# A change to a kernel

A Trainium2 kernel in raw Bass. Each change is traced through the code before it is run; then its result is given, and at the end why.

## The inputs

From the reference program:

~~~python
kernel_name = 'mk_gnn_ffn_d1_gnn_r32_0107b0'
~~~

The reference program's inputs, by name, type and shape:

~~~text
x: float32 [625, 256]
src: int32 [20000]
dst: int32 [20000]
L0_gnn_W0: float32 [512, 256]
L0_gnn_b0: float32 [256]
L0_gnn_W1: float32 [512, 256]
L0_gnn_b1: float32 [256]
L0_gnn_W2: float32 [512, 256]
L0_gnn_b2: float32 [256]
L0_gnn_Wf: float32 [1024, 256]
L0_gnn_bf: float32 [256]
L0_ffn_Wg: float32 [256, 8]
L0_ffn_bg: float32 [8]
L0_ffn_W1: float32 [8, 256, 512]
L0_ffn_b1: float32 [8, 512]
L0_ffn_W2: float32 [8, 512, 256]
L0_ffn_b2: float32 [8, 256]
~~~

## The kernel

This version passes the check below. Parts that the changes do not touch are left out, as marked.

~~~python
import concourse.bass as bass
from concourse import mybir
from contextlib import ExitStack
import numpy as np
NODES = 625
EDGES = 20000
D = 256
LEVELS = 3
EXPERTS = 8
HID = 512
EPS = 1e-5
P = 128
NT = -(-NODES // P)
NPAD = NT * P
LAST = NODES - (NT - 1) * P
KC = D // P
HC = HID // P
EP = 125
ET = EDGES // EP
EH = 2
# ... lines 21 to 27 left out
PANES = 4
# ... lines 29 to 38 left out
def chunks_before(u):
    return chunks_of(u)[0][0] if u < UNITS else CHUNKS
def turn_of_chunk(k):
    return 0 if k < UNROLL else 1 + (k - UNROLL) // (2 * UNROLL)
WD = 36
GRING = 2
# ... lines 45 to 51 stand in the diff
WARM_DEGREE, WARM_NORM, WARM_GATE, WARM_ROUTE, WARM_GATHER = 10, 12, 4, 10, 24
MAX_TILES = (2 * NODES + EXPERTS * (P - 1)) // P
MAX_PAIRS = MAX_TILES // 2
SLOT_TILES = 2 * (MAX_PAIRS + 2)
SPARE = NODES
FIXED = -(-2 * NODES // P)
AHEAD = 5
assert FIXED % 4 == 2 and SPARE + P <= NPAD + P
def build(nc, x, src, dst, W, B, Wf, bf, Wg, bg, W1, b1, W2, b2, out):
# ... lines 61 to 64 left out
    AX = mybir.AxisListType
    ds = bass.ds
    ctx = ExitStack()
    with ctx:
        def sb(name, shape, dt, scope=ctx):
            return scope.enter_context(nc.sbuf_tensor(name, shape, dt))
        def sem(name):
            return ctx.enter_context(nc.semaphore(name))
# ... lines 73 to 76 left out
        x_sb = sb("x_sb", [P, NT, D], f32)
        x1_sb = sb("x1_sb", [P, NT, D], f32)
        ident = sb("ident", [P, P], f32)
        ones_sq = sb("ones_sq", [P, P], f32r)
        ones_bf = sb("ones_bf", [P, P], bf16)
# ... lines 82 to 90 left out
        x2_rows = nc.dram_tensor("x2_rows", (NPAD + P, D), f32, kind="Internal").ap()
        count_lo = sb("count_lo", [P, P], i16)
        count_key = sb("count_key", [P, NT, max(TURN_W)], i16)
        gnn = ExitStack()
# ... lines 95 to 115 stand in the diff
        ys_lo = sb("ys_lo", [P, NT, D], f32r, gnn)
        xn = x1_sb
# ... lines 118 to 197 left out
        bank = [ctx.enter_context(nc.psum_tensor(f"bank{i}", [P, 512], f32)) for i in range(2)]
        cnt_ps = ctx.enter_context(nc.psum_tensor("cnt_ps", [P, 1024], f32))
        bank += [cnt_ps[:, 0:512], cnt_ps[:, 512:1024]]
        bank += [ctx.enter_context(nc.psum_tensor("bank4", [P, 512], f32))]
        g_ps = [ctx.enter_context(nc.psum_tensor(f"g_ps{i}", [P, 512], f32)) for i in range(3)]
        def g_tile(t):
            return g_ps[t // 2][:, (t % 2) * D:(t % 2) * D + D]
# ... lines 205 to 212 left out
        consts = sem("consts")
# ... lines 214 to 217 left out
        b_ready = sem("b_ready")
# ... lines 219 to 251 left out
        rstd_rough = sem("rstd_rough")
        newton_done = sem("newton_done")
# ... lines 254 to 261 stand in the diff
        meta_ready = sem("meta_ready")
        a_added = sem("a_added")
# ... lines 264 to 271 stand in the diff
        ys_hi_done = sem("ys_hi_done")
        ys_ready = sem("ys_ready")
        z_done = sem("z_done")
        g_done = sem("g_done")
        x1_ready = sem("x1_ready")
# ... lines 277 to 290 left out
        x_got = [sem(f"x_got{b}") for b in range(FIXED + 2)]
        x_t_done = sem("x_t_done")
        scattered = sem("scattered")
# ... lines 294 to 300 left out
        y_ready = sem("y_ready")
        experts_ready = sem("experts_ready")
# ... lines 303 to 316 stand in the diff
        def xn_bank(i):
            (a, b) = HALVES[Z_OUT[i][0]]
# ... lines 319 to 329 stand in the diff
        def pairs(eng):
            return eng.value_load(pairs_i[0:1, 0:1], min_val=0, max_val=MAX_PAIRS - FIXED // 2)
        def odd_tile(eng):
            return eng.value_load(pairs_i[0:1, 1:2], min_val=0, max_val=1)
        def first_experts(kind):
            _, ids = nc.values_load_multi_w_load_instructions(
# ... lines 336 to 370 left out
        def _(sp):
            def load_weights(l):
                if l < LEVELS:
                    sp.dma_start(w_stage[:, 0:2, :, :],
                                 W[l].rearrange("(h k p) d -> p h k d", h=2, k=KC)).then_inc(w_in[l], 16)
                sp.dma_start(w_stage[:, 2, :, :],
                             Wf[l * D:(l + 1) * D, :].rearrange("(k p) d -> p k d", k=KC)).then_inc(w_in[l], 16)
            sp.dma_start(dst_nat[:], dst.rearrange("(q j e) -> q j e", j=EH, e=EP)).then_inc(dst_in, 16)
            sp.dma_start(src_nat[:], src.rearrange("(q j e) -> q j e", j=EH, e=EP)).then_inc(src_in, 16)
            sp.wait_ge(x_zeroed, 1)
            sp.dma_start(x_sb[:, 0:NT - 1, :], x_rows).then_inc(x_in, 16)
            sp.dma_start(x_sb[0:LAST, NT - 1, :], x[(NT - 1) * P:NODES, :]).then_inc(x_in, 16)
            load_weights(0)
            sp.wait_ge(b_zeroed, 1)
# ... lines 385 to 390 stand in the diff
                sp.dma_start(w1_sb[:, e, :, :], W1[e].rearrange("(k p) h -> p k h", k=KC)).then_inc(ffn_w_in, 16)
                sp.dma_start(w2_sb[:, e, :, :], W2[e].rearrange("(k p) d -> p k d", k=HC)).then_inc(ffn_w_in, 16)
            for l in range(1, LEVELS + 1):
                sp.wait_ge(w_split, l)
                load_weights(l)
            sp.wait_ge(x1_ready, NT)
            sp.dma_start(out[0:(NT - 1) * P, :].rearrange("(t p) d -> p t d", p=P), x1_sb[:, 0:NT - 1, :])\
                .then_inc(x1_stored, 16)
            sp.dma_start(out[(NT - 1) * P:NODES, :], x1_sb[0:LAST, NT - 1, :]).then_inc(x1_stored, 16)
            sp.dma_start(out[SPARE:, :], x1_sb[:, 0, :]).then_inc(x1_stored, 16)
            for e in range(EXPERTS):
# ... lines 402 to 408 stand in the diff
            def chain(ins):
                n[0] += 1
                ins.then_inc(pool_chain, 1)
                pool.wait_ge(pool_chain, n[0])
            pool.memset(x_sb[:, NT - 1, :], 0.0).then_inc(x_zeroed, 1)
            chain(pool.memset(ident[:], 0.0))
            pool.affine_select(out=ident[:], in_=ident[:], compare_op=ALU.not_equal, fill=1.0, base=0,
                               pattern=[[-1, P]], channel_multiplier=1).then_inc(consts, 1)
# ... lines 417 to 426 left out
            last.then_inc(consts, 1)
            pool.memset(ones_bf[:], 1.0).then_inc(consts, 1)
            pool.iota(steps[:], pattern=[[WD, MAX_PASSES]], base=0, channel_multiplier=0,
                      allow_small_or_imprecise_dtypes=True).then_inc(consts, 1)
            pool.memset(a_f[:], 0.0).then_inc(a_zeroed, 1)
            chain(pool.memset(tri_bf[:], 0.0))
# ... lines 433 to 441 stand in the diff
            chain(pool.tensor_tensor(newton[:], newton[:], var_eps[:], ALU.mult))
            chain(pool.tensor_scalar(newton[:], newton[:], -0.5, 1.5, ALU.mult, ALU.add))
            chain(pool.tensor_tensor(rstd[:], rstd[:], newton[:], ALU.mult))
            chain(pool.tensor_tensor(shift[:], mv[:, :, 0], rstd[:], ALU.mult))
# ... lines 446 to 463 stand in the diff
                    parts = [(0, w_stage[:, 1, :, :]), (1, w_stage[:, 0, :, :]), (2, w_stage[:, 2, :, :])]
                for i, part in parts:
                    pool.tensor_copy(w_hi[:, r, :, i * D:(i + 1) * D], part).then_inc(pool_chain, 1)
# ... lines 467 to 478 left out
            lo, hi = span_bc[0:1, 0, :], span_bc[0:1, 1, :]
# ... lines 480 to 527 left out
            more = pairs(pool)
            is_odd = odd_tile(pool)
# ... lines 530 to 538 left out
            with pool.Fori(0, more) as p:
                for h in range(2):
# ... lines 541 to 545 left out
                    pool.wait_ge(get_taken, p * 2 + (h + 1))
                    pool.sem_inc(pool_turn, 1)
# ... lines 548 to 558 stand in the diff
            act.activation(std[:], ident[:, 0:NT], ACT.Sqrt)
            act.activation(a_hi[:, 2:, :], ident[:, 0:1].unsqueeze(2).broadcast_to((P, NT - 2, AW)), ACT.Copy,
                           scale=0.0).then_inc(a_zeroed, 1)
# ... lines 562 to 565 left out
            act.wait_ge(consts, 2)
            act.copy(iota_lo[:], count_lo[:].unsqueeze(2).broadcast_to((P, P, CT))).then_inc(tables, 1)
# ... lines 568 to 576 left out
            def chunk_starts(a):
                _, starts = nc.values_load_multi_w_load_instructions(
                    base_i[0:1, a:a + 8], engines=(mybir.EngineType.Activation,), min_val=0, max_val=NODES - 1,
                    skip_runtime_bounds_check_because="the least of a chunk's node numbers, which are below NODES")
                return starts
            def write_pair(g, a, starts):
                for k in (a, a + 1):
                    act.wait_ge(pane_done, k + 1)
                    if k >= 2:
                        act.wait_ge(a_written, k - 1)
                    act.copy((a_hi, a_f)[k % 2][:, :, ds(starts[k - a], TURN_W[g])],
                             pane(k).rearrange("p (n w) -> p n w", n=NT)).then_inc(a_written, 1)
            def write_chunks(g, a, b):
                for a in range(a, b, 8):
                    starts = chunk_starts(a)
                    for k in range(a, a + 8, 2):
                        write_pair(g, k, starts[k - a:k - a + 2])
# ... lines 594 to 602 left out
            def w_upper(i):
                act.copy(w_hi[:, 0, :, i * D:(i + 1) * D], w_stage[:, (1, 0, 2)[i], :, :]).then_inc(w_hi_done, 1)
            def ht_upper(i):
                (h, c) = Z_OUT[i]
# ... lines 607 to 620 stand in the diff
            xn_row(0)
            starts = chunk_starts(16)
            for j in range(4):
                write_pair(1, 16 + 2 * j, starts[2 * j:2 * j + 2])
# ... lines 625 to 628 left out
            for j in range(4):
                write_pair(2, 24 + 2 * j, starts[2 * j:2 * j + 2])
                if j < 3:
                    w_upper(j)
            key_table(4)
            starts = chunk_starts(32)
# ... lines 635 to 653 stand in the diff
                    act.wait_ge(gen_written, turn * UNROLL + (c + 2))
                    act.wait_ge(gen_done, turn * UNROLL + (c + 1))
                    act.copy(a_f[:, :, ds(start, WD)], gen_pane(c)).then_inc(gen_written, 1)
            act.wait_ge(meta_ready, 1)
            with act.If(general(act) > 0):
                act.sem_inc(gen_written, 2)
                act.wait_ge(gen_ready, 1)
                with act.Fori(0, pass_count(act)) as v:
                    act.wait_ge(gen_base, v + 1)
                    act.sem_inc(pass_begun, 1)
                    with act.Fori(0, TURNS) as g:
# ... lines 665 to 694 stand in the diff
                act.wait_ge(xc_t_ps, i + 1)
                act.copy(xc_t[:, :, i * P:(i + 1) * P],
                         bank[i % 2][:, 0:D].rearrange("p (k s) -> p k s", k=KC)).then_inc(xc_t_ready, 1)
            act.wait_ge(newton_done, 1)
            for t in range(NT):
                act.activation(x2_hi[:, t, :], xc[:, t, :], ACT.Copy, scale=rstd[:, t:t + 1]).then_inc(x2_hi_done, 1)
            for t in range(NT):
                act.activation(x2_f[:, t, :], xc[:, t, :], ACT.Copy, scale=rstd[:, t:t + 1]).then_inc(x2_f_done, 1)
# ... lines 703 to 726 left out
            more = pairs(act)
# ... lines 728 to 736 left out
        def _(dve):
            n = [0]
            def mark(ins):
                n[0] += 1
                ins.then_inc(vec, 1)
            def wait_marked():
                dve.wait_ge(vec, n[0])
            def chain(ins):
                mark(ins)
                wait_marked()
# ... lines 747 to 769 left out
            def relative_keys(t0, c0, c1):
# ... lines 771 to 774 left out
                lo = span_bc[0:EP, 0, c0:c1].unsqueeze(2).unsqueeze(3).broadcast_to((EP, c1 - c0, n_i // EH, EH))
# ... lines 776 to 832 left out
            for i in range(3):
                dve.wait_ge(w_hi_done, i + 1)
                last = dve.tensor_tensor(w_lo[:, 0, :, i * D:(i + 1) * D], w_stage[:, (1, 0, 2)[i], :, :],
                                         w_hi[:, 0, :, i * D:(i + 1) * D].bitcast(f32), ALU.subtract)
# ... lines 837 to 839 left out
            hot_pair(12)
# ... lines 841 to 860 stand in the diff
                dve.wait_ge(a_written, ready)
                for u in range(NT):
                    dve.tensor_tensor(a_hi[:, u, COLS[h]], a_hi[:, u, COLS[h]].bitcast(f32), a_f[:, u, COLS[h]],
                                      ALU.add).then_inc(a_added, 1)
            hot_pair(13)
            hot_pair(14)
            hot_pair(15)
# ... lines 868 to 882 stand in the diff
                                  gen_span[0:EP, 0, :].unsqueeze(2).broadcast_to((EP, UNITS, CT)), ALU.subtract)
# ... lines 884 to 899 left out
            with dve.If(general(dve) > 0):
# ... lines 901 to 919 left out
                with dve.Fori(0, pass_count(dve)) as v:
                    dve.wait_ge(gen_written, v * UNITS + 2)
                    dve.sem_inc(pass_begun, 1)
                    gen_windows()
                    dve.wait_ge(gen_base, v + 1)
                    dve.sem_inc(pass_begun, 1)
                    with dve.Fori(0, TURNS) as g:
                        gen_hot_turn(v * TURNS + g, g)
                    dve.tensor_scalar(gen_span[:, 0, :], gen_span[:, 0, :], float(WD), float(NPAD),
                                      ALU.add, ALU.min).then_inc(gen_moved, 1)
                    dve.wait_ge(gen_moved, v + 1)
# ... lines 931 to 990 stand in the diff
                last = dve.bn_aggr(mv[:, t, :], stats[:, t, :])
            chain(last)
            dve.tensor_scalar(var_eps[:], mv[:, :, 1], EPS, None, ALU.add).then_inc(var_ready, 1)
            for t in range(NT):
                dve.tensor_scalar(xc[:, t, :], x1_sb[:, t, :], mv[:, t, 0:1], None, ALU.subtract).then_inc(xc_ready, 1)
# ... lines 996 to 1106 left out
            more = pairs(dve)
# ... lines 1108 to 1121 left out
        def _(pe):
            def exact3(out_, lhs, rhs, first, last):
                (lh, ll), (rh, rl) = lhs, rhs
                pe.matmul(out_, lh, rh, start=first, stop=False, skip_group_check=True)
                pe.matmul(out_, lh, rl, start=False, stop=False, skip_group_check=True)
                return pe.matmul(out_, ll, rh, start=False, stop=last, skip_group_check=True)
# ... lines 1128 to 1130 left out
            pe.wait_ge(consts, 4)
            pe.wait_ge(span_ready, 1)
            pe.matmul(span_cols(0), ones_sq[0:EQ, :].bitcast(f32), span_diag[:, 0, :], start=True, stop=True)\
                .then_inc(span_ps, 1)
            pe.wait_ge(edge_nat_done, 2)
            for a in (1, 0):
# ... lines 1137 to 1156 stand in the diff
                    pe.wait_ge(hot_made, u + 2)
                for k, i0, n_i in chunks_of(u):
                    if k >= PANES:
                        pe.wait_ge(a_written, k - PANES + 1)
                    for i in range(i0, i0 + n_i):
                        last = pe.matmul(pane(k), hot_lo[:, u % RING, :, i], hot_keys(u)[:, 0, :, i],
                                         start=i == i0, stop=i == i0 + n_i - 1, skip_group_check=True)
                    last.then_inc(pane_done, 1)
# ... lines 1165 to 1181 left out
            for i, (h, c) in enumerate(Z_OUT):
                a, b = HALVES[h]
                for t in range(a // P, b // P):
# ... lines 1185 to 1209 stand in the diff
                    pe.wait_ge(gen_written, turn * UNROLL + (c + 1))
                    if c % GRING == 0:
                        pe.wait_ge(gen_hot, turn * UNROLL + (c + GRING))
                    for i in range(CT):
                        last = pe.matmul(bank[c % 2][:, 0:NT * WD], hot_lo[:, c % GRING, :, i],
# ... lines 1215 to 1217 left out
                    pe.matmul(gen_pane(c), ident[:], a_f[:, :, ds(start, WD)], start=False, stop=True,
                              skip_group_check=True).then_inc(gen_done, 1)
# ... lines 1220 to 1232 left out
            def degrees(ones, a_t):
                for u in range(NT):
                    pe.wait_ge(a_added, NT + u + 1)
                    for cols in parts:
                        last = pe.matmul(cnt_ps[:, cols], ones, a_t[:, u, cols], start=u == 0, stop=u == NT - 1,
                                         skip_group_check=True)
                last.then_inc(cnt_done, 1)
            with pe.If(is_general > 0):
                degrees(ones_sq[:].bitcast(f32), a_f)
# ... lines 1242 to 1334 stand in the diff
                pe.wait_ge(xc_ready, t + 1)
                if t >= 2:
                    pe.wait_ge(xc_t_ready, t - 1)
                for k in range(KC):
                    last = pe.transpose(bank[t % 2][:, k * P:(k + 1) * P], xc[:, t, k * P:(k + 1) * P], ident[:])
# ... lines 1340 to 1342 left out
            for t in range(NT):
                pe.wait_ge(xc_t_ready, t + 1)
                o = bank[4][:, t * EXPERTS:(t + 1) * EXPERTS]
                for k in range(KC):
                    last = pe.matmul(o, xc_t[:, k, t * P:(t + 1) * P], wg_sb[:, k, :], start=k == 0, stop=k == KC - 1,
                                     skip_group_check=True)
# ... lines 1349 to 1352 left out
            pe.matmul(before, tri_bf[:], both_bf[:].rearrange("p t e -> p (t e)"), start=True, stop=False,
                      skip_group_check=True)
# ... lines 1355 to 1357 left out
            for t in range(NT):
                last = pe.matmul(total, ones_bf[:], both_bf[:, t, :], start=False, stop=t == NT - 1,
                                 skip_group_check=True)
# ... lines 1361 to 1415 left out
            more = pairs(pe)
# ... lines 1417 to 1449 left out
~~~

## The check

Each version is built for the chip and then run in the instruction-level simulator with its race detector on. The run must end, and the outputs must be finite and agree with the reference within bounds. A version can fail by a data race, a semaphore race, a deadlock, NaN or inf, wrong values, a read of memory that it has not written, or a refusal by the build. The simulator fills memory that was never written with NaN and refuses most reads of bytes that still belong to an earlier tile.

## Change 1, to the kernel above

~~~diff
--- before.py
+++ after.py
@@ -45,7 +45,6 @@
 AW = NPAD + WD
 MAX_PASSES = -(-NODES // WD)
 LOW = 32
-BR = LOW + LEVELS + 1
 KEY = 1024
 assert 2 * CT * EP < 4096
 assert GRING * NT * WD * CT <= RING * KSLOT
@@ -95,21 +94,22 @@
         w_stage = sb("w_stage", [P, 3, KC, D], f32, gnn)
         w_hi = sb("w_hi", [P, 2, KC, 3 * D], f32r, gnn)
         w_lo = sb("w_lo", [P, 2, KC, 3 * D], f32r, gnn)
-        b_rows = sb("b_rows", [BR, D], f32, gnn)
-        b_split = sb("b_split", [BR, D], f32r, gnn)
-        row_pick = sb("row_pick", [BR, LEVELS + 1, P], f32r, gnn)
+        b_rows = sb("b_rows", [P, D], f32, gnn)
+        b_split = sb("b_split", [P, D], f32r, gnn)
+        row_pick = sb("row_pick", [P, P], f32r, gnn)
+        row_mask = sb("row_mask", [P, LEVELS + 1], f32, gnn)
+        b0_col = sb("b0_col", [P, KC], f32, gnn)
         a_f = sb("a_f", [P, NT, AW], f32, gnn)
         a_hi = sb("a_hi", [P, NT, AW], f32r, gnn)
-        rdeg = sb("rdeg", [P, NPAD], f32, gnn)
         cnt_f = sb("cnt_f", [P, NPAD], f32, gnn)
-        cnt_r = sb("cnt_r", [BR, NPAD], f32r, gnn)
+        cnt_r = sb("cnt_r", [P, NPAD], f32r, gnn)
         diag = sb("diag", [P, NT, P], f32, gnn)
         deg_col = sb("deg_col", [P, NT], f32, gnn)
         rdeg_col = sb("rdeg_col", [P, NT], f32, gnn)
-        b_level = sb("b_level", [BR, LEVELS, D], f32r, gnn)
+        b_level = sb("b_level", [P, LEVELS - 1, D], f32r, gnn)
         ut_hi = sb("ut_hi", [P, KC, NPAD], f32r, gnn)
         ut_lo = sb("ut_lo", [P, KC, NPAD], f32r, gnn)
-        ht_f = sb("ht_f", [P, KC, NPAD], f32, gnn)
+        z0 = sb("z0", [P, KC, NPAD], f32, gnn)
         ht_hi = sb("ht_hi", [P, KC, NPAD], f32r, gnn)
         ht_lo = sb("ht_lo", [P, KC, NPAD], f32r, gnn)
         ys_hi = sb("ys_hi", [P, NT, D], f32r, gnn)
@@ -254,8 +254,11 @@
         xn_ready = sem("xn_ready")
         xn_t_done = sem("xn_t_done")
         ht_hi_done = sem("ht_hi_done")
-        ht_f_done = sem("ht_f_done")
-        h0_copied = sem("h0_copied")
+        own0_ps = sem("own0_ps")
+        own0_ready = sem("own0_ready")
+        own0_scaled = sem("own0_scaled")
+        z0_ready = sem("z0_ready")
+        x_added = sem("x_added")
         g_added = sem("g_added")
         ht_ready = sem("ht_ready")
         a_written = sem("a_written")
@@ -264,8 +267,7 @@
         cnt_done = sem("cnt_done")
         cnt_read = sem("cnt_read")
         rdeg_ready = sem("rdeg_ready")
-        rdeg_ps = sem("rdeg_ps")
-        u0_ready = sem("u0_ready")
+        b0_in = sem("b0_in")
         ut_hi_done = sem("ut_hi_done")
         ut_ready = sem("ut_ready")
         ys_done = sem("ys_done")
@@ -303,14 +305,13 @@
         row_pairs_ready = sem("row_pairs_ready")
         row_ps = sem("row_ps")
         rows_ready = sem("rows_ready")
-        all_scattered = sem("all_scattered")
         pool_turn = sem("pool_turn")
         x1_stored = sem("x1_stored")
+        all_scattered = sem("all_scattered")
         block = ctx.enter_context(nc.Block())
         x_rows = x[0:(NT - 1) * P, :].rearrange("(t p) d -> p t d", p=P)
         HALVES = [(0, 3 * P), (3 * P, NPAD)]
         Z_OUT = [(h, c) for h in range(2) for c in range(KC)]
-        Z_ORDER = (2, 3, 0, 1)
         def part(i):
             (h, c) = Z_OUT[i]
             return slice(*HALVES[h]), c
@@ -319,11 +320,11 @@
             return (bank[2], bank[3], bank[4], g_ps[0])[i][:, 0:b - a]
         def z_bank(i):
             return bank[i][:, 0:HALVES[Z_OUT[i][0]][1] - HALVES[Z_OUT[i][0]][0]]
-        def rdeg_bank(h):
-            return (bank[4][:, 0:HALVES[0][1]], g_ps[2][:, D:2 * D])[h]
-        YS_ORDER = (3, 4, 0, 1, 2)
-        def ys_bank(l, j):
-            return bank[(4, 2, 3)[j % 3] if l == 0 else (4, 0, 1)[j % 3]][:, 0:D]
+        def own0_bank(i):
+            (a, b) = HALVES[Z_OUT[i][0]]
+            return (g_ps[0], bank[4])[i % 2][:, 0:b - a]
+        def ys_bank(l, t):
+            return bank[(4, 2, 3, 2, 3)[t] if l == 0 else (4, 2, 3)[t % 3]][:, 0:D]
         COLS = [slice(0, SPLIT), slice(SPLIT, NPAD)]
         def gather_ps():
             return bank[0].rearrange("p (k s) -> p k s", k=KC)
@@ -385,6 +386,7 @@
             for i, b in enumerate(B + [bf]):
                 for row in (i, LOW + i):
                     sp.dma_start(b_rows[row:row + 1, :], b.unsqueeze(0)).then_inc(small_in, 16)
+            sp.dma_start(b0_col[:], B[0].rearrange("(k p) -> p k", k=KC)).then_inc(b0_in, 16)
             sp.dma_start(wg_sb[:], Wg.rearrange("(k p) e -> p k e", k=KC)).then_inc(ffn_w_in, 16)
             sp.dma_start(bg_bc[:], bg.partition_broadcast(P)).then_inc(ffn_w_in, 16)
             for e in range(EXPERTS):
@@ -402,7 +404,13 @@
                 sp.dma_start(b1_bc[:, e, :], b1[e].partition_broadcast(P)).then_inc(ffn_b_in, 16)
             sp.dma_start(b2_bc[:], b2.rearrange("e d -> (e d)").partition_broadcast(P)
                          .rearrange("p (e d) -> p e d", e=EXPERTS)).then_inc(ffn_b_in, 16)
-            sp.wait_ge(all_scattered, 1)
+            sp.wait_ge(experts_ready, 2)
+            more = pairs(sp)
+            is_odd = odd_tile(sp)
+            for h in range(2):
+                sp.wait_ge(x_got[h], more * 16 + 16)
+            sp.wait_ge(scattered, more * 32 + is_odd * 16 + FIXED * 16)
+            sp.sem_inc(all_scattered, 1)
         @block.gpsimd
         def _(pool):
             n = [0]
@@ -433,9 +441,8 @@
             pool.affine_select(out=tri_bf[:], in_=tri_bf[:], compare_op=ALU.is_ge, fill=1.0, base=0,
                                pattern=[[-1, P]], channel_multiplier=1).then_inc(consts, 1)
             pool.wait_ge(consts, 1)
-            pool.tensor_tensor(row_pick[:], ident[0:BR, 0:LEVELS + 1].unsqueeze(2).broadcast_to((BR, LEVELS + 1, P)),
-                               ident[0:BR, LOW:LOW + LEVELS + 1].unsqueeze(2).broadcast_to((BR, LEVELS + 1, P)),
-                               ALU.add).then_inc(b_ready, 1)
+            chain(pool.tensor_tensor(row_mask[:], ident[:, 0:LEVELS + 1], ident[:, LOW:LOW + LEVELS + 1], ALU.add))
+            pool.tensor_copy(row_pick[:], row_mask[:, LEVELS:].broadcast_to((P, P))).then_inc(b_ready, 1)
             pool.wait_ge(var_ready, 1)
             pool.wait_ge(rstd_rough, 1)
             chain(pool.tensor_tensor(newton[:], rstd[:], rstd[:], ALU.mult))
@@ -446,18 +453,18 @@
             pool.tensor_scalar(shift[:], shift[:], -1.0, None, ALU.mult).then_inc(rstd_ready, 1)
             pool.wait_ge(small_in, 16 * 2 * (LEVELS + 1))
             chain(pool.tensor_copy(b_split[:], b_rows[:]))
-            pool.tensor_tensor(b_split[LOW:, :], b_rows[LOW:, :], b_split[LOW:, :].bitcast(f32), ALU.subtract)\
-                .then_inc(b_ready, 1)
+            pool.tensor_tensor(b_split[LOW:2 * LOW, :], b_rows[LOW:2 * LOW, :], b_split[LOW:2 * LOW, :].bitcast(f32),
+                               ALU.subtract).then_inc(b_ready, 1)
             pool.wait_ge(b_ready, 2)
-            for l in range(LEVELS):
-                pool.tensor_tensor(b_level[:, l, :], b_split[:].bitcast(f32),
-                                   row_pick[:, l, 0:1].bitcast(f32).broadcast_to((BR, D)), ALU.mult).then_inc(b_ready, 1)
-                pool.wait_ge(b_ready, 3 + l)
+            for l in range(1, LEVELS):
+                pool.tensor_tensor(b_level[:, l - 1, :], b_split[:].bitcast(f32),
+                                   row_mask[:, l:l + 1].broadcast_to((P, D)), ALU.mult).then_inc(b_ready, 1)
             def split_weights(l):
                 r = l % 2
                 pool.wait_ge(w_in[l], 32 if l < LEVELS else 16)
                 if l >= 2:
-                    pool.wait_ge(z_done if l - 2 < LEVELS else g_done, 4 * (l - 1))
+                    pool.wait_ge(z_done, 4 * (l - 1))
+                    pool.wait_ge(g_added, l - 1)
                 parts = [(2, w_stage[:, 2, :, :])]
                 if l < LEVELS:
                     chain(pool.tensor_tensor(w_stage[:, 0, :, :], w_stage[:, 0, :, :], w_stage[:, 1, :, :], ALU.subtract))
@@ -548,11 +555,6 @@
                     gather(h, row_get[:, h:h + 1])
             with pool.If(is_odd > 0):
                 late_scatter(more * 2 + FIXED, 0, more * 2 + 1)
-                pool.wait_ge(scattered, more * 32 + (FIXED + 1) * 16)
-            pool.wait_ge(scattered, more * 32 + FIXED * 16)
-            for h in range(2):
-                pool.wait_ge(x_got[h], more * 16 + 16)
-            pool.sem_inc(all_scattered, 1)
         @block.scalar
         def _(act):
             act.wait_ge(consts, 1)
@@ -607,14 +609,17 @@
                 act.wait_ge(xn_t_done, i + 1)
                 a, b = HALVES[h]
                 act.copy(ht_hi[:, c, a:b], xn_bank(i)).then_inc(ht_hi_done, 1)
-                act.copy(ht_f[:, c, a:b], xn_bank(i)).then_inc(h0_copied, 1)
-            def ys_upper(l, j):
-                t = j if l == 0 else YS_ORDER[j]
-                act.wait_ge(ys_done, l * NT + j + 1)
+            def own0_out(i):
+                cols, c = part(i)
+                act.wait_ge(own0_ps, i + 1)
+                act.activation(z0[:, c, cols], own0_bank(i), ACT.Identity, bias=b0_col[:, c:c + 1])\
+                    .then_inc(own0_ready, 1)
+            def ys_upper(l, t):
+                act.wait_ge(ys_done, l * NT + t + 1)
                 if l == 0:
-                    act.copy(ys_hi[:, t, :], ys_bank(l, j)).then_inc(ys_hi_done, 1)
+                    act.copy(ys_hi[:, t, :], ys_bank(l, t)).then_inc(ys_hi_done, 1)
                 else:
-                    act.activation(ys_hi[:, t, :], ys_bank(l, j), ACT.Copy, scale=rdeg_col[:, t:t + 1])\
+                    act.activation(ys_hi[:, t, :], ys_bank(l, t), ACT.Copy, scale=rdeg_col[:, t:t + 1])\
                         .then_inc(ys_hi_done, 1)
             write_chunks(1, 8, 16)
             act.wait_ge(rstd_ready, 1)
@@ -635,19 +640,32 @@
             for j in range(4):
                 write_pair(2, 32 + 2 * j, starts[2 * j:2 * j + 2])
                 ht_upper(j)
-            write_chunks(3, 40, 48)
+            def write_units(g, u):
+                starts = chunk_starts(chunks_before(u))
+                for j in range(2):
+                    write_pair(g, chunks_before(u) + 2 * j, starts[2 * j:2 * j + 2])
+                return starts[4:]
+            def write_rest(g, u, starts):
+                for j in range(2):
+                    write_pair(g, chunks_before(u) + 2 * j, starts[2 * j:2 * j + 2])
+            rest = write_units(3, 24)
+            write_rest(3, 26, rest)
             ys_upper(0, 0)
-            write_chunks(3, 48, 56)
+            rest = write_units(3, 28)
+            act.wait_ge(b0_in, 16)
             ys_upper(0, 1)
-            starts = chunk_starts(56)
-            for j in range(2):
-                write_pair(4, 56 + 2 * j, starts[2 * j:2 * j + 2])
+            own0_out(0)
+            write_rest(3, 30, rest)
             ys_upper(0, 2)
-            for j in range(2, 4):
-                write_pair(4, 56 + 2 * j, starts[2 * j:2 * j + 2])
+            rest = write_units(4, 32)
+            own0_out(1)
             ys_upper(0, 3)
-            write_chunks(4, 64, 72)
+            write_rest(4, 34, rest)
+            own0_out(2)
+            rest = write_units(4, 36)
             ys_upper(0, 4)
+            write_rest(4, 38, rest)
+            own0_out(3)
             def gen_write_turn(turn, g):
                 for c in range(UNROLL):
                     start = gen_start(act, g * UNROLL + c)
@@ -665,30 +683,19 @@
                         gen_write_turn(v * TURNS + g, g)
                 act.drain().then_inc(gen_complete, 1)
             act.wait_ge(cnt_read, 1)
-            act.copy(cnt_r[:], cnt_f[0:BR, :]).then_inc(cnt_read, 1)
-            for i in Z_ORDER:
-                cols, c = part(i)
-                act.wait_ge(u0_ready, c + 1)
-                act.copy(ut_hi[:, c, cols], ht_f[:, c, cols]).then_inc(ut_hi_done, 1)
+            act.copy(cnt_r[:], cnt_f[:]).then_inc(cnt_read, 1)
             for l in range(LEVELS):
-                for j, i in enumerate(Z_ORDER):
+                for i in range(4):
                     cols, c = part(i)
-                    if l == LEVELS - 1:
-                        continue
-                    act.wait_ge(z_done, 4 * l + j + 1)
-                    act.activation(ut_hi[:, c, cols], z_bank(i), ACT.Relu).then_inc(ut_hi_done, 1)
+                    if l == 0:
+                        act.wait_ge(z0_ready, i + 1)
+                    else:
+                        act.wait_ge(z_done, 4 * l + i + 1)
+                    act.activation(ut_hi[:, c, cols], z0[:, c, cols] if l == 0 else z_bank(i), ACT.Relu)\
+                        .then_inc(ut_hi_done, 1)
                 if l < LEVELS - 1:
-                    for j in range(NT):
-                        ys_upper(l + 1, j)
-                to = ht_hi if l < LEVELS - 1 else ut_hi
-                if l < LEVELS - 1:
-                    act.wait_ge(g_added, l + 1)
-                else:
-                    act.wait_ge(z_done, 4 * l + 2)
-                for j, i in enumerate(Z_ORDER):
-                    cols, c = part(i)
-                    act.wait_ge(ht_f_done, 4 * l + j + 1)
-                    act.copy(to[:, c, cols], ht_f[:, c, cols]).then_inc(ht_hi_done, 1)
+                    for t in range(NT):
+                        ys_upper(l + 1, t)
             act.wait_ge(var_ready, 2)
             act.activation(std[:], var_eps[:], ACT.Sqrt).then_inc(std_ready, 1)
             for i in range(NT):
@@ -841,20 +848,18 @@
             for i in range(4):
                 (a, b), c = HALVES[Z_OUT[i][0]], Z_OUT[i][1]
                 dve.wait_ge(ht_hi_done, i + 1)
-                dve.wait_ge(h0_copied, i + 1)
                 dve.tensor_tensor(ht_lo[:, c, a:b], xn_bank(i), ht_hi[:, c, a:b].bitcast(f32),
                                   ALU.subtract).then_inc(ht_ready, 1)
             dve.wait_ge(flagged, 1)
             chain(dve.tensor_reduce(meta[:], flags[:], AX.X, ALU.max))
             dve.tensor_scalar(meta_i[:], meta[:], 0.0, None, ALU.is_ge).then_inc(meta_ready, 1)
-            def ys_lower(l, j):
-                t = j if l == 0 else YS_ORDER[j]
-                dve.wait_ge(ys_hi_done, l * NT + j + 1)
+            def ys_lower(l, t):
+                dve.wait_ge(ys_hi_done, l * NT + t + 1)
                 if l == 0:
-                    dve.tensor_tensor(ys_lo[:, t, :], ys_bank(l, j), ys_hi[:, t, :].bitcast(f32),
+                    dve.tensor_tensor(ys_lo[:, t, :], ys_bank(l, t), ys_hi[:, t, :].bitcast(f32),
                                       ALU.subtract).then_inc(ys_ready, 1)
                 else:
-                    dve.scalar_tensor_tensor(ys_lo[:, t, :], ys_bank(l, j), rdeg_col[:, t:t + 1],
+                    dve.scalar_tensor_tensor(ys_lo[:, t, :], ys_bank(l, t), rdeg_col[:, t:t + 1],
                                              ys_hi[:, t, :].bitcast(f32), ALU.mult, ALU.subtract)\
                         .then_inc(ys_ready, 1)
             def add_halves(h, ready):
@@ -868,15 +873,15 @@
             ys_lower(0, 0)
             dve.wait_ge(tables, 6)
             hot_pair(16)
+            ys_lower(0, 1)
             hot_pair(17)
-            ys_lower(0, 1)
+            ys_lower(0, 2)
             add_halves(0, SPLIT_CHUNK)
-            ys_lower(0, 2)
             hot_pair(18)
+            ys_lower(0, 3)
             hot_pair(19)
-            ys_lower(0, 3)
+            ys_lower(0, 4)
             add_halves(1, CHUNKS)
-            ys_lower(0, 4)
             def gen_windows():
                 dve.tensor_tensor(edge_rel[:, 1, :].rearrange("p (c i) -> p c i", i=CT),
                                   edge_key[:].rearrange("p (c i) -> p c i", i=CT),
@@ -931,60 +936,55 @@
             dve.wait_ge(cnt_done, 1)
             dve.tensor_copy(cnt_f[:], cnt_ps[:, 0:NPAD]).then_inc(cnt_read, 1)
             dve.wait_ge(cnt_read, 1)
-            dve.wait_ge(h0_copied, 4)
-            for c in range(KC):
-                dve.tensor_tensor(ht_f[:, c, :], ht_f[:, c, :], cnt_f[:], ALU.mult).then_inc(u0_ready, 1)
-            for j, i in enumerate(Z_ORDER):
+            def scale_own0(i):
                 cols, c = part(i)
-                dve.wait_ge(ut_hi_done, j + 1)
-                dve.tensor_tensor(ut_lo[:, c, cols], ht_f[:, c, cols], ut_hi[:, c, cols].bitcast(f32),
-                                  ALU.subtract).then_inc(ut_ready, 1)
-            chain(dve.tensor_tensor(diag[:], cnt_f[:].rearrange("p (t m) -> p t m", t=NT),
-                                    ident[:].unsqueeze(1).broadcast_to((P, NT, P)), ALU.mult))
-            chain(dve.tensor_reduce(deg_col[:], diag[:], AX.X, ALU.add))
+                dve.wait_ge(own0_ready, i + 1)
+                dve.tensor_tensor(z0[:, c, cols], z0[:, c, cols], cnt_f[:, cols], ALU.mult).then_inc(own0_scaled, 1)
+            def add_gathered(i):
+                cols, c = part(i)
+                dve.wait_ge(own0_scaled, i + 1)
+                dve.wait_ge(z_done, i + 1)
+                dve.tensor_tensor(z0[:, c, cols], z0[:, c, cols], z_bank(i), ALU.add).then_inc(z0_ready, 1)
+            def ut_lower(l, i):
+                cols, c = part(i)
+                dve.wait_ge(ut_hi_done, 4 * l + i + 1)
+                dve.scalar_tensor_tensor(ut_lo[:, c, cols], z0[:, c, cols] if l == 0 else z_bank(i), 0.0,
+                                         ut_hi[:, c, cols].bitcast(f32), ALU.max, ALU.subtract).then_inc(ut_ready, 1)
+            for i in range(4):
+                scale_own0(i)
+            add_gathered(0)
+            mark(dve.tensor_tensor(diag[:], cnt_f[:].rearrange("p (t m) -> p t m", t=NT),
+                                   ident[:].unsqueeze(1).broadcast_to((P, NT, P)), ALU.mult))
+            add_gathered(1)
+            ut_lower(0, 0)
+            ut_lower(0, 1)
+            add_gathered(2)
+            wait_marked()
+            mark(dve.tensor_reduce(deg_col[:], diag[:], AX.X, ALU.add))
+            add_gathered(3)
+            ut_lower(0, 2)
+            ut_lower(0, 3)
+            wait_marked()
             chain(dve.tensor_scalar(deg_col[:], deg_col[:], 1.0, None, ALU.max))
             dve.reciprocal(rdeg_col[:], deg_col[:]).then_inc(rdeg_ready, 1)
             dve.wait_ge(rdeg_ready, 1)
-            dve.tensor_tensor(diag[:], rdeg_col[:].unsqueeze(2).broadcast_to((P, NT, P)),
-                              ident[:].unsqueeze(1).broadcast_to((P, NT, P)), ALU.mult).then_inc(rdeg_ready, 1)
-            for l in range(LEVELS):
-                if l == 0:
-                    dve.wait_ge(ut_ready, 4)
-                else:
-                    dve.wait_ge(ht_ready, 4 * (l + 1))
-                for j, i in enumerate(Z_ORDER):
-                    cols, c = part(i)
-                    if l < LEVELS - 1:
-                        dve.wait_ge(ut_hi_done, 4 * (l + 1) + j + 1)
-                        dve.scalar_tensor_tensor(ut_lo[:, c, cols], z_bank(i), 0.0, ut_hi[:, c, cols].bitcast(f32),
-                                                 ALU.max, ALU.subtract).then_inc(ut_ready, 1)
-                    else:
-                        dve.wait_ge(z_done, 4 * l + j + 1)
-                    if l == 0 and j == 0:
-                        dve.wait_ge(rdeg_ps, 1)
-                        dve.tensor_copy(rdeg[:, 0:HALVES[0][1]], rdeg_bank(0)).then_inc(rdeg_ready, 1)
-                        dve.tensor_copy(rdeg[:, HALVES[0][1]:], rdeg_bank(1)).then_inc(rdeg_ready, 1)
-                        dve.wait_ge(rdeg_ready, 4)
-                    dve.scalar_tensor_tensor(ht_f[:, c, cols], z_bank(i), 0.0, rdeg[:, cols],
-                                             ALU.max, ALU.mult).then_inc(ht_f_done, 1)
-                if l < LEVELS - 1:
-                    for j in range(NT):
-                        ys_lower(l + 1, j)
-                for j, i in enumerate(Z_ORDER):
-                    cols, c = part(i)
-                    dve.wait_ge(ht_hi_done, 4 * (l + 1) + j + 1)
-                    hi, lo = (ht_hi, ht_lo) if l < LEVELS - 1 else (ut_hi, ut_lo)
-                    dve.tensor_tensor(lo[:, c, cols], ht_f[:, c, cols], hi[:, c, cols].bitcast(f32),
-                                      ALU.subtract).then_inc(ht_ready, 1)
-            G_ORDER = (4, 0, 1, 2, 3)
-            for t in G_ORDER:
+            dve.wait_ge(g_added, 1)
+            for t in range(NT):
+                dve.tensor_tensor(x1_sb[:, t, :], g_tile(t), x_sb[:, t, :], ALU.add).then_inc(x_added, 1)
+            for l in range(1, LEVELS):
+                for t in range(NT):
+                    ys_lower(l, t)
+                for i in range(4):
+                    ut_lower(l, i)
+            dve.wait_ge(x_added, NT)
+            for t in range(NT):
                 same_bank = [u for u in range(NT) if u // 2 == t // 2]
-                dve.wait_ge(g_done, max(YS_ORDER.index(u) + 1 for u in same_bank))
-                dve.tensor_tensor(x1_sb[:, t, :], g_tile(t), x_sb[:, t, :], ALU.add).then_inc(x1_ready, 1)
-                n_x1 = G_ORDER.index(t) + 1
-                if n_x1 in (1, 3, NT):
-                    dve.wait_ge(x1_ready, n_x1)
-                    for u in G_ORDER[max(n_x1 - 2, 0):n_x1]:
+                dve.wait_ge(g_done, same_bank[-1] + 1)
+                dve.scalar_tensor_tensor(x1_sb[:, t, :], g_tile(t), rdeg_col[:, t:t + 1], x1_sb[:, t, :],
+                                         ALU.mult, ALU.add).then_inc(x1_ready, 1)
+                if t == same_bank[-1]:
+                    dve.wait_ge(x1_ready, t + 1)
+                    for u in same_bank:
                         last = dve.bn_stats(stats[:, u, :], x1_sb[:, u, :])
             chain(last)
             for t in range(NT):
@@ -1137,20 +1137,26 @@
                 for j in range(EH):
                     last = pe.transpose(bank[3 + a][0:EP, j * EQ:(j + 1) * EQ], edge_nat[:, a, j, :], ident[0:EQ, 0:EQ])
             last.then_inc(edge_t_done, 1)
-            def ys_product(l, j):
-                t = j if l == 0 else YS_ORDER[j]
-                r, cols, o = l % 2, slice(t * P, (t + 1) * P), ys_bank(l, j)
+            def ys_product(l, t):
+                r, cols, o = l % 2, slice(t * P, (t + 1) * P), ys_bank(l, t)
                 (hi, lo) = (ht_hi, ht_lo) if l == 0 else (ut_hi, ut_lo)
                 for k in range(KC):
                     last = exact3(o, (hi[:, k, cols], lo[:, k, cols]),
                                   (w_hi[:, r, k, 0:D], w_lo[:, r, k, 0:D]), k == 0, k == KC - 1)
                 last.then_inc(ys_done, 1)
-            def g_product(l, t, hi=ht_hi, lo=ht_lo):
+            def own0_product(i):
+                cols, c = part(i)
+                m = slice(D + c * P, D + (c + 1) * P)
+                for k in range(KC):
+                    last = exact3(own0_bank(i), (w_hi[:, 0, k, m], w_lo[:, 0, k, m]),
+                                  (ht_hi[:, k, cols], ht_lo[:, k, cols]), k == 0, k == KC - 1)
+                last.then_inc(own0_ps, 1)
+            def g_product(l, t, hi, lo, first=False):
                 r, cols = l % 2, slice(t * P, (t + 1) * P)
                 for k in range(KC):
                     last = exact3(g_tile(t), (hi[:, k, cols], lo[:, k, cols]),
-                                  (w_hi[:, r, k, 2 * D:], w_lo[:, r, k, 2 * D:]), False,
-                                  l == LEVELS and k == KC - 1)
+                                  (w_hi[:, r, k, 2 * D:], w_lo[:, r, k, 2 * D:]), first and t % 2 == 0 and k == 0,
+                                  l in (0, LEVELS) and k == KC - 1)
                 return last
             def sum_unit(u):
                 if u % 2 == 0:
@@ -1185,25 +1191,33 @@
                     pe.wait_ge(xn_ready, t + 1)
                     last = pe.transpose(xn_bank(i)[:, t * P - a:(t + 1) * P - a], xn[:, t, c * P:(c + 1) * P], ident[:])
                 last.then_inc(xn_t_done, 1)
-            for u in range(20, 28):
+            def sum_pair(u):
                 sum_unit(u)
+                sum_unit(u + 1)
+            for u in range(20, 28, 2):
+                sum_pair(u)
             pe.wait_ge(w_split, 1)
             pe.wait_ge(ht_ready, 4)
             ys_product(0, 0)
-            for u in range(28, 32):
-                sum_unit(u)
+            sum_pair(28)
             ys_product(0, 1)
-            for u in range(32, 34):
-                sum_unit(u)
+            own0_product(0)
+            sum_pair(30)
             ys_product(0, 2)
-            for u in range(34, 36):
-                sum_unit(u)
+            sum_pair(32)
             pe.wait_ge(ys_ready, 1)
+            own0_product(1)
+            pe.wait_ge(ys_ready, 2)
             ys_product(0, 3)
-            for u in range(36, 40):
-                sum_unit(u)
-            pe.wait_ge(ys_ready, 2)
+            sum_pair(34)
+            pe.wait_ge(own0_ready, 1)
+            own0_product(2)
+            sum_pair(36)
+            pe.wait_ge(ys_ready, 3)
             ys_product(0, 4)
+            sum_pair(38)
+            pe.wait_ge(own0_ready, 2)
+            own0_product(3)
             def gen_sum_turn(turn, g):
                 for c in range(UNROLL):
                     start = gen_start(pe, g * UNROLL + c)
@@ -1242,93 +1256,72 @@
             with pe.Else():
                 degrees(ones_sq[:], a_hi)
             pe.wait_ge(a_written, CHUNKS)
-            pe.wait_ge(b_ready, 2 + LEVELS)
-            for t in range(NT):
-                pe.matmul(g_tile(t), row_pick[:, LEVELS, :], b_split[:], start=t % 2 == 0, stop=False,
-                          skip_group_check=True)
-            for t in range(NT):
-                last = g_product(0, t)
-            last.then_inc(g_added, 1)
-            def gathered_sum(l, i, y_parts, a_t, first, last):
+            def gathered_sum(i, y_parts, a_t, first):
                 cols, c = part(i)
                 m = slice(c * P, (c + 1) * P)
                 for u in range(NT):
                     for y in y_parts:
                         step = pe.matmul(z_bank(i), y[:, u, m], a_t[:, u, cols],
                                          start=first and u == 0 and y is y_parts[0],
-                                         stop=last and u == NT - 1 and y is y_parts[-1], skip_group_check=True)
-                if last:
-                    step.then_inc(z_done, 1)
-            def own_part(l, i, bias, cnt, first, last):
+                                         stop=u == NT - 1 and y is y_parts[-1], skip_group_check=True)
+                step.then_inc(z_done, 1)
+            def own_part(l, i, bias, cnt):
                 cols, c = part(i)
                 m = slice(c * P, (c + 1) * P)
-                pe.matmul(z_bank(i), bias[:, l, m], cnt[:, cols], start=first, stop=False, skip_group_check=True)
+                pe.matmul(z_bank(i), bias[:, l - 1, m], cnt[:, cols], start=True, stop=False, skip_group_check=True)
                 for k in range(KC):
-                    step = exact3(z_bank(i), (w_hi[:, l % 2, k, D + c * P:D + (c + 1) * P],
-                                              w_lo[:, l % 2, k, D + c * P:D + (c + 1) * P]),
-                                  (ut_hi[:, k, cols], ut_lo[:, k, cols]), False, last and k == KC - 1)
-                if last and c == KC - 1:
-                    step.then_inc(z_done, KC)
+                    exact3(z_bank(i), (w_hi[:, l % 2, k, D + c * P:D + (c + 1) * P],
+                                       w_lo[:, l % 2, k, D + c * P:D + (c + 1) * P]),
+                           (ut_hi[:, k, cols], ut_lo[:, k, cols]), False, False)
             def add_h(l):
-                pe.wait_ge(ht_ready, 4 * (l + 1))
                 for t in range(NT):
-                    step = g_product(l, t)
+                    step = g_product(l, t, ut_hi, ut_lo, l == 1)
                 step.then_inc(g_added, 1)
             def level_sums(l, y_parts, a_t, bias, cnt):
                 if l == 0:
-                    pe.wait_ge(ys_ready, NT)
                     for i in range(4):
                         if i == 2:
-                            pe.wait_ge(cnt_read, 2)
-                        gathered_sum(l, i, y_parts, a_t, True, False)
-                    pe.wait_ge(ut_ready, 4)
-                    for i in Z_ORDER[:2]:
-                        own_part(l, i, bias, cnt, False, True)
-                    pe.wait_ge(rdeg_ready, 2)
-                    flat = diag[:].rearrange("p t m -> p (t m)")
-                    pe.matmul(rdeg_bank(0), ones_sq[:].bitcast(f32), flat[:, slice(*HALVES[0])], start=True, stop=True,
-                              skip_group_check=True)
-                    pe.matmul(rdeg_bank(1), ones_sq[:].bitcast(f32), flat[:, slice(*HALVES[1])], start=False, stop=True,
-                              skip_group_check=True).then_inc(rdeg_ps, 1)
-                    for i in Z_ORDER[2:]:
-                        own_part(l, i, bias, cnt, False, True)
+                            pe.wait_ge(cnt_read, 1)
+                        gathered_sum(i, y_parts, a_t, True)
                 else:
-                    pe.wait_ge(ut_ready, 4 * l + 2)
-                    pe.wait_ge(ht_f_done, 4 * (l - 1) + 2)
-                    own_part(l, 2, bias, cnt, True, False)
-                    own_part(l, 3, bias, cnt, True, False)
-                    pe.wait_ge(rdeg_ready, 4)
-                    for j in range(NT):
-                        if j == 1:
-                            pe.wait_ge(ht_f_done, 4 * l)
-                        if j == YS_ORDER.index(0):
-                            pe.wait_ge(ut_ready, 4 * l + 4)
-                        if j >= 3:
-                            pe.wait_ge(ys_ready, l * NT + j - 2)
-                        ys_product(l, j)
+                    pe.wait_ge(ut_ready, 4 * (l - 1) + 2)
+                    own_part(l, 0, bias, cnt)
+                    own_part(l, 1, bias, cnt)
+                    for t in range(NT):
+                        if t == 1:
+                            pe.wait_ge(ut_ready, 4 * l)
+                        if t >= 3:
+                            pe.wait_ge(ys_ready, l * NT + t - 2)
+                        ys_product(l, t)
                     pe.wait_ge(ys_ready, l * NT + 3)
-                    own_part(l, 1, bias, cnt, True, False)
+                    own_part(l, 3, bias, cnt)
+                    pe.wait_ge(x_added, NT)
+                    add_h(l)
                     pe.wait_ge(ys_ready, (l + 1) * NT)
-                    own_part(l, 0, bias, cnt, True, False)
-                    for i in (2, 3):
-                        gathered_sum(l, i, y_parts, a_t, False, True)
-                    if l < LEVELS - 1:
-                        add_h(l)
-                    for i in (0, 1):
-                        gathered_sum(l, i, y_parts, a_t, False, True)
+                    own_part(l, 2, bias, cnt)
+                    for i in range(4):
+                        gathered_sum(i, y_parts, a_t, False)
             for l in range(LEVELS):
                 if l:
                     pe.wait_ge(w_split, l + 1)
+                if l == 1:
+                    pe.wait_ge(cnt_read, 2)
                 with pe.If(is_general > 0):
-                    level_sums(l, [ys_hi[:].bitcast(f32), ys_lo[:].bitcast(f32)], a_f, b_level[:].bitcast(f32),
-                               cnt_f[0:BR, :])
+                    level_sums(l, [ys_hi[:].bitcast(f32), ys_lo[:].bitcast(f32)], a_f, b_level[:].bitcast(f32), cnt_f)
                 with pe.Else():
                     level_sums(l, [ys_hi, ys_lo], a_hi, b_level, cnt_r)
-            add_h(LEVELS - 1)
+                if l == 0:
+                    pe.wait_ge(b_ready, 2 + (LEVELS - 1))
+                    pe.wait_ge(own0_ready, 4)
+                    for t in range(NT):
+                        pe.matmul(g_tile(t), row_pick[:], b_split[:], start=t % 2 == 0, stop=False, skip_group_check=True)
+                    for t in range(NT):
+                        last = g_product(0, t, ht_hi, ht_lo)
+                    last.then_inc(g_added, 1)
             pe.wait_ge(w_split, LEVELS + 1)
-            for j, t in enumerate(YS_ORDER):
-                if j in (0, 2):
-                    pe.wait_ge(ht_ready, 4 * LEVELS + (4 if j else 2))
+            for t in range(NT):
+                if t in (0, 3):
+                    pe.wait_ge(ut_ready, 4 * LEVELS - (0 if t else 2))
                 g_product(LEVELS, t, ut_hi, ut_lo).then_inc(g_done, 1)
             keep_busy(WARM_NORM)
             for t in range(NT):
~~~

### Trace

1. Hunks in order.
- Constants: BR removed.
- Buffers: b_rows, b_split, cnt_r and b_level go to P rows. row_pick becomes [P, P]. row_mask, b0_col and z0 are new. rdeg and ht_f are gone.
- Semaphores: own0_ps, own0_ready, own0_scaled, z0_ready, x_added and b0_in are new; ht_f_done, h0_copied, rdeg_ps and u0_ready are gone.
- Banks: own0_bank uses g_ps[0] and bank[4]; ys_bank is (4,2,3,2,3) at level 0 and 4,2,3 cycled later. rdeg_bank and Z_ORDER are gone.
- SP: a b0_col load, and the final waits moved from Pool.
- Pool: row_mask, two b_level products, split_weights also waits on g_added.
- ACT: own0_out, write_units/write_rest, a new level loop.
- DVE: new order of ys_lower and add_halves, z0 work, late rdeg_col, x_added, scaled final sum.
- PE: own0_product, a changed level_sums, bias and h0 term after level 0, ut as the g operand.

2. Is the algebra kept? Level 0 was gathered + W(h·cnt) + b·cnt. It is now `(own0 + b0)`, times `cnt_f`, plus z_bank(i), which is the same. For g, levels 1 to 3 accumulate ut·Wf unscaled and the last sum multiplies by `rdeg_col[:, t:t + 1]`; the level 0 term sits in x1_sb through x_added. This agrees, since scaling rows commutes with the product.

3. Bias rows. row_mask column l is one on partitions l and 32+l. b_level[:, l-1] masks those rows, and cnt has the same value on every partition, so the matmul gives (hi+lo)·cnt. b_ready runs 1, 2, 3, 4, and PE waits for `2 + (LEVELS - 1)` = 4. Whether the memset behind b_zeroed covers all of b_rows is in lines left out.

4. PSUM at level 0. own0(0) takes g_ps[0] after ht_ready 4, so xn_bank(3) has been read. own0(1) takes bank[4] after ys_ready 1, which frees ys(0,0). ys(0,3) takes bank[2] after ys_ready 2; ys(0,4) takes bank[3] after ys_ready 3. own0(2) waits own0_ready 1, own0(3) waits own0_ready 2. Each reuse has its wait.

5. The removed `pe.wait_ge(ys_ready, NT)`: can gathered_sum read ys_lo too early? DVE now issues `ys_lower(0, 4)` before `add_halves(1, CHUNKS)`. PE's degrees waits a_added up to 10, which comes from that later DVE work. The Trainium skill gives the Vector queue as strict FIFO, and ys_lower has itself waited for ys_hi_done 5. The same chain covers the reads of banks 2 and 3 before cnt_ps is written.

6. Deadlock in the interleave? PE's sum_pair(34) needs hot_pair(17), which DVE issues after ys_lower(0,1). That needs ys_upper(0,1), which ACT reaches after units 28 and 29. ACT then drains own0_out(0), units 30 and 31, ys(0,2), units 32 and 33, own0_out(1), ys(0,3), units 34 and 35. PE has issued each producer by then. Chunks: 40 at unit 24, two per unit, 72 at unit 40. No cycle appears; the ring depth and SPLIT_CHUNK are in lines left out.

7. Bank reuse at level 1. own_part(1,0) and (1,1) wait `ut_ready` 2; DVE has read banks 0 and 1 in add_gathered before those ut_lower calls. ys_product(1,0) takes bank[4], free since own0_ready 4. At t=1, ut_ready 4 frees bank[2] and bank[3]. At t=3 and t=4 the waits are ys_ready 6 and 7. own_part(1,3) waits 8, and own_part(1,2) waits 10. Level 2 is the same with ut_ready 6 and 8 and ys_ready 11, 12, 13 and 15. These close.

8. rdeg_col: who orders its write before ACT's read? The write is `dve.reciprocal(rdeg_col[:], deg_col[:]).then_inc(rdeg_ready, 1)`. DVE issues it after ut_lower(0,3), which brings ut_ready to 4. The first other reader is ACT, in ys_upper(1,0): `act.wait_ge(ys_done, l * NT + t + 1)`, that is ys_done 6, followed by `act.activation(ys_hi[:, t, :], ys_bank(l, t), ACT.Copy, scale=rdeg_col[:, t:t + 1])`. ACT's own waits in the level 0 pass are z0_ready 1 to 4, all met before the reciprocal. None is on rdeg_ready.

9. Could the order come through PE? ys_done 6 comes from ys_product(1,0). Before it, PE waits cnt_read, b_ready 4, own0_ready 4, w_split 2, cnt_read 2 and `ut_ready` 2. In DVE order ut_ready 2 comes from ut_lower(0,1), before deg_col is even reduced. w_split 2 comes from Pool's split_weights(1), which has no z_done or g_added wait at l=1. The old line `pe.wait_ge(rdeg_ready, 4)` ahead of ys_product was the only such link, and the diff removes it. `pe.wait_ge(x_added, NT)`, which would imply the reciprocal, stands after all five ys_products.

10. Do later tiles close it? ys_product(1,1) waits ut_ready 4, still before the reciprocal. t=3 waits ys_ready 6, from DVE after the reciprocal, so only tiles 0 to 2 are exposed. The sole rdeg_ready wait left in the printed code is DVE's own. Queues on different engines have no order without a semaphore, so ACT's read and DVE's write of rdeg_col are unordered.

11. Does timing hide it? PE runs the bias and h0 products between the levels, which may let DVE finish first, so values might come out right. The ordering is absent on every schedule, and a race detector looks at that. If ACT did win, it would read unwritten rdeg_col; that is a consequence of the same fault.

12. Remaining places. Weight slot 0 is refilled after z_done 4 and g_added 1, slot 1 after z_done 8 and g_added 2; both cover every reader. add_h(1) starts each g bank with start=True at even t, clearing the bits for the odd tile, after x_added 5. The final g_product waits ut_ready 10, then 12 at t=3. On SP, the waits before `all_scattered` repeat Pool's old ones with the same totals. SBUF use shrinks by rdeg, most of row_pick and one level of b_level.

13. Weighing. Arithmetic, counts and bank reuse hold on the printed lines. The firm fault is the lost order between the DVE reciprocal into rdeg_col and ACT's scale read at level 1, tiles 0 to 2. The forecast is a data race in SBUF; a read of unwritten memory is the less likely label.

Verdict before the run: it fails with a data race (chance of passing: 7 in 100).

### Result

The version was refused by the build.

~~~text
ValueError: Your last dimension for in_L0_gnn_b0 ap.ap=[[1, 128], [128, 2]] isn't contiguous! This results in O(n) DMAs for 1 element each. Fix or silence with `dma_start(..., allow_slow_non_contiguous=True)` or `with nc.allow_non_contiguous_dma(reason=...)`, which add [1, 1] padding
  line 1439, in kernel: build(nc, ap["x"], ap["src"], ap["dst"], [g["W0"], g["W1"], g["W2"]], [g["b0"], g["b1"], g["b2"]],
  line 371, in build: @block.sync
  line 389, in _: sp.dma_start(b0_col[:], B[0].rearrange("(k p) -> p k", k=KC)).then_inc(b0_in, 16)
~~~

## Trying a fix

The build refuses the load at line 389. `B[0].rearrange("(k p) -> p k", k=KC)` puts node-sized step 128 last: the pattern `[[1, 128], [128, 2]]` has 128 partitions by 2 elements, so 256 transfers of one element each. The change added this `b0_col` load. This repair brings `b0` in by contiguous rows and turns it to a column on chip. `z0` is free until `own0_out(0)`, so it can stage a partition broadcast; DVE masks it with `ident` and reduces each block of 128, which keeps exactly one bias per partition. A permission flag would keep the tiny transfers. Steps 8 to 10 name a separate fault which the refusal hid: ACT needs a wait for `rdeg_ready` before its scale read.

~~~diff
--- before.py
+++ after.py
@@ -269,4 +269,5 @@
         rdeg_ready = sem("rdeg_ready")
         b0_in = sem("b0_in")
+        b0_ready = sem("b0_ready")
         ut_hi_done = sem("ut_hi_done")
         ut_ready = sem("ut_ready")
@@ -387,5 +388,5 @@
                 for row in (i, LOW + i):
                     sp.dma_start(b_rows[row:row + 1, :], b.unsqueeze(0)).then_inc(small_in, 16)
-            sp.dma_start(b0_col[:], B[0].rearrange("(k p) -> p k", k=KC)).then_inc(b0_in, 16)
+            sp.dma_start(z0[:, 0, 0:D], B[0].partition_broadcast(P)).then_inc(b0_in, 16)
             sp.dma_start(wg_sb[:], Wg.rearrange("(k p) e -> p k e", k=KC)).then_inc(ffn_w_in, 16)
             sp.dma_start(bg_bc[:], bg.partition_broadcast(P)).then_inc(ffn_w_in, 16)
@@ -620,4 +621,5 @@
                     act.copy(ys_hi[:, t, :], ys_bank(l, t)).then_inc(ys_hi_done, 1)
                 else:
+                    act.wait_ge(rdeg_ready, 1)
                     act.activation(ys_hi[:, t, :], ys_bank(l, t), ACT.Copy, scale=rdeg_col[:, t:t + 1])\
                         .then_inc(ys_hi_done, 1)
@@ -653,5 +655,5 @@
             ys_upper(0, 0)
             rest = write_units(3, 28)
-            act.wait_ge(b0_in, 16)
+            act.wait_ge(b0_ready, 1)
             ys_upper(0, 1)
             own0_out(0)
@@ -852,4 +854,8 @@
                                   ALU.subtract).then_inc(ht_ready, 1)
             dve.wait_ge(flagged, 1)
+            dve.wait_ge(b0_in, 16)
+            b0_blocks = z0[:, 0, 0:D].rearrange("p (k m) -> p k m", k=KC)
+            chain(dve.tensor_tensor(b0_blocks, b0_blocks, ident[:].unsqueeze(1).broadcast_to((P, KC, P)), ALU.mult))
+            dve.tensor_reduce(b0_col[:], b0_blocks, AX.X, ALU.add).then_inc(b0_ready, 1)
             chain(dve.tensor_reduce(meta[:], flags[:], AX.X, ALU.max))
             dve.tensor_scalar(meta_i[:], meta[:], 0.0, None, ALU.is_ge).then_inc(meta_ready, 1)
~~~

The new load has contiguous rows, and `b0_ready` orders both the column and the reuse of `z0` before ACT writes there. The `rdeg_ready` wait closes the race of step 8; the reciprocal depends only on level 0 work that ACT has already issued, so no cycle arises. No buffer is added, only one semaphore. The risk lies in faults that the refusal still hid, such as the moved SP waits or bank reuse in left-out lines. Passing is somewhat more likely than not. Chance of passing: 62 in 100.

The patched version passed the check.

The run confirms that the row load with the on-chip column builds and gives right values, though it was not run on a chip. The patch cures the refusal. The `rdeg_ready` wait was not tested alone, so its need is not proven. Only the first such wait adds order; later ones repeat it. The load now moves P copies of `b0`, and `own0_out(0)` also depends on two more DVE instructions. "node-sized step 128" is wrong: the step is P, while NODES is 625.

## Why change 1 failed

The builder's message sets the deciding rule: in raw Bass a DMA access pattern must end in a contiguous dimension unless explicit permission is given, on the call or with `nc.allow_non_contiguous_dma(reason=...)`. The Trainium skill's DMA page gives the ground for it, that a strided last dimension lowers to one descriptor per element. Before the change `b0` came in only as whole rows of `b_rows` through `b.unsqueeze(0)`, and entered level 0 through `own_part`, so no column of it was loaded.

On a chip. The build refuses this version, so no program exists and nothing reaches a chip.

The trace in hindsight. The place that no step tested is the `b0_col` load. Step 1 lists "a b0_col load", and step 3 treats only the bias rows. The new DMA was taken as legal without writing out its access pattern, while the other printed rearranged loads keep d, e or h last.

Step 13 puts the race first as the firm fault, although a build refusal precedes any run. Step 9 is wrong that `pe.wait_ge(rdeg_ready, 4)` was the only old link: the old `pe.wait_ge(ht_f_done, 4 * (l - 1) + 2)` also stood ahead of ys_product, and DVE raised ht_f_done only after its own `dve.wait_ge(rdeg_ready, 4)`; at level 0 PE had also waited with `pe.wait_ge(rdeg_ready, 2)`, a count reached only after the reciprocal. The diff removes these three waits of PE and lowers the old `pe.wait_ge(ut_ready, 4 * l + 2)`, which at level 1 also needed DVE work after the reciprocal, to count 2, so the gap that steps 8 to 10 find holds on recount: ys_done 6 needs only ut_ready 2, and tile 1 only ut_ready 4, both reached before the reciprocal; ys_ready 6 first covers it, at tile 3. The patched version does not have this gap, since ACT now waits for rdeg_ready. That the race detector would have reported it is likely, but no run got that far without the wait.

To carry over. When a change adds a DMA, write out both access patterns with real numbers and check that the last dimension has step 1 or that the builder's explicit permission is given. Do this before tracing semaphores, since a build check is met before any race.
